# A change to a kernel

A Trainium2 kernel in raw Bass. Each change is traced through the code before it is run; then its result is given, and at the end why.

## The inputs

The reference program's inputs, by name, type and shape:

~~~text
L0_attn_x: float32 [4, 1024, 128]
L0_attn_W_Q: float32 [512, 128]
L0_attn_W_K: float32 [512, 128]
L0_attn_W_V: float32 [512, 128]
L0_attn_W_g_w: float32 [512, 128]
L0_attn_W_g_b: float32 [512]
L0_attn_W_O: float32 [128, 512]
L0_attn_decay_log: float32 [8]
L0_ffn_router_w: float32 [8, 128]
L0_ffn_w1: float32 [8, 256, 128]
L0_ffn_w2: float32 [8, 128, 256]
L1_attn_norm_w: float32 [128]
L1_attn_Win: float32 [128, 256]
L1_attn_b_in: float32 [256]
L1_attn_conv_w: float32 [256, 1, 4]
L1_attn_conv_b: float32 [256]
L1_attn_A: float32 [256, 16, 16]
L1_attn_Bm: float32 [256, 16, 1]
L1_attn_Cm: float32 [256, 1, 16]
L1_attn_Wout: float32 [256, 128]
L1_attn_b_out: float32 [128]
L1_ffn_router_w: float32 [128, 8]
L1_ffn_w1: float32 [8, 128, 512]
L1_ffn_b1: float32 [8, 512]
L1_ffn_w2: float32 [8, 512, 128]
L1_ffn_b2: float32 [8, 128]
L1_ffn_sw1: float32 [128, 512]
L1_ffn_sb1: float32 [512]
L1_ffn_sw2: float32 [512, 128]
L1_ffn_sb2: float32 [128]
~~~

## The kernel

This version passes the check below. Parts that the changes do not touch are left out, as marked.

~~~python
from contextlib import ExitStack
import numpy as np
import concourse.bass as bass
from concourse import mybir
F32 = mybir.dt.float32
U32 = mybir.dt.uint32
ALU = mybir.AluOpType
ACT = mybir.ActivationFunctionType
AX = mybir.AxisListType
P = 128
BATCH, SEQ, D = 4, 1024, 128
CHUNKS = SEQ // P
WIDE = BATCH * P
HEADS, DK = 8, 64
# ... lines 15 to 19 left out
def at(i, per_turn, k):
    return i * per_turn + k
def wide(ap, n=BATCH):
    return ap.rearrange("p (b f) -> p b f", b=n)
class Scope:
    def __init__(self, nc, ctx, name):
        self.nc, self.ctx, self.name = nc, ctx, name
    def sb(self, name, cols, parts=P):
        return self.ctx.enter_context(self.nc.sbuf_tensor(f"{self.name}_{name}", [parts, cols], F32))
    def bank(self, name):
        return self.ctx.enter_context(self.nc.psum_tensor(f"{self.name}_{name}", [P, 512], F32))
    def sem(self, name):
        return self.ctx.enter_context(self.nc.semaphore(f"{self.name}_{name}"))
TILES = BATCH * CHUNKS
EXPERTS = 8
HID0, HID1 = 256, 512
CAPACITY = int(np.ceil(2 * 1.25 * BATCH * SEQ / EXPERTS))
BIG = 3.0e38
GROUP = 2 * P
ROW = D + 1
# ... lines 40 to 50 stand in the diff
        self.mean, self.var, self.vpe, self.rstd, self.mhalf, self.apart, self.wide_var, self.both = (
            S.sb(n, TILES) for n in "mean var vpe rstd mhalf apart wide_var both".split())
    def of_chunk(self, dve, xs, i):
        for b in range(BATCH):
            last = dve.bn_stats(self.stats[:, bass.ds(i * 6 * BATCH + 6 * b, 6)], xs[:, bass.ds(i * WIDE + b * P, P)])
        return last
class Front:
    def __init__(self, S, ident, of, turns=2):
        self.ident, self.of = ident, of
        self.xn = [S.sb(f"xn{k}", WIDE) for k in range(turns)]
        self.turn = [S.bank(f"turn{k}") for k in range(turns)]
        self.filled, self.moments, self.rstd_ready, self.held = (
            S.sem(n) for n in "filled moments rstd_ready held".split())
# ... lines 64 to 68 left out
        for tiles in parts:
# ... lines 70 to 76 left out
        mean, var, vpe, apart = (t[:, tiles] for t in (self.of.mean, self.of.var, self.of.vpe, self.of.apart))
# ... lines 78 to 95 left out
    def transpose(self, pe, i, k):
        pe.wait_ge(self.normal, i + 1)
        for b in range(BATCH):
            mm = pe.transpose(self.turn[k][:, b * P:(b + 1) * P], self.xn[k][:, b * P:(b + 1) * P], self.ident[:, :])
# ... lines 100 to 107 stand in the diff
                                           for n in ("first_row", "weights_at"))
def attention_phase(nc, xs, of, x, wq, wk, wv, wg, bg, wo, decay_all, decay_pair, ident_d, lag_d, causal_d, tpos_d, left_d,
                    queue, results, coming, sorting, table, sorted_rows, router, rank, before,
# ... lines 111 to 119 stand in the diff
        best, next_best, top = (S.sb(n, BATCH) for n in "best next_best top".split())
        count, blocks, until = (S.sb(n, EXPERTS) for n in "count blocks until".split())
# ... lines 122 to 126 left out
        ident, lag, causal, tpos = S.sb("ident", P), S.sb("lag", P), S.sb("causal", P), S.sb("tpos", P)
# ... lines 128 to 149 left out
        front = Front(S, ident, of, 1)
        turn, stp = front.turn[0], S.bank("stp")
# ... lines 152 to 157 left out
        CLEAR, NOTHING = queue_view.shape[1] // CHUNKS, results_view.shape[1] // CHUNKS
        empty = S.sb("empty", CLEAR)
        zero = S.sb("zero", NOTHING)
        v4 = v1[:, :].rearrange("p (b h j) -> p b h j", b=BATCH, h=HEADS)
# ... lines 162 to 168 stand in the diff
        all_regions = sorted_rows[0:EXPERTS * REGION, :].rearrange("(e c p r) f -> c p e (r f)", e=EXPERTS, c=CHUNKS, p=P)
        NTABLES, NWEIGHTS = 8, 5
        LAST = CHUNKS - 1
        def of_pair(t, p):
# ... lines 173 to 179 stand in the diff
                if c == 1:
                    sp.wait_ge(s["loaded"], 16 * NWEIGHTS)
                sp.dma_start(xs[:, c * WIDE:(c + 1) * WIDE].rearrange("p (b f) -> p b f", b=BATCH),
# ... lines 183 to 194 stand in the diff
                for c in range(CHUNKS):
                    sp.dma_start(view[:, c * width:(c + 1) * width], blank[:, :]).then_inc(s["region_cleared"], 16)
            sp.wait_ge(s["region_cleared"], 16 * (3 * CHUNKS + 1))
            sp.wait_ge(s["coming_in"], 16 * len(coming))
        @block.scalar
        def _(act):
# ... lines 201 to 235 left out
            def rows_of(j):
# ... lines 237 to 249 stand in the diff
                    rows_of(i - 1)
                if not (last and p >= PAIRS - AHEAD_PAIRS):
                    evacuated(*target(i, p))
                if p == 1 and not last:
# ... lines 254 to 259 stand in the diff
                act.activation(mask[:, h * P:(h + 1) * P], lag[:, :], ACT.Exp,
# ... lines 261 to 264 left out
            act.activation(kpow[:, :], lg[:, 0:HEADS], ACT.Exp, scale=left[:, 0:1]).then_inc(s["tables"], 1)
            act.activation(gchunk[:, :], lg[:, HEADS:], ACT.Exp, scale=float(P)).then_inc(s["tables"], 1)
            act.wait_ge(s["gmul"], 2)
# ... lines 268 to 277 stand in the diff
            with act.Fori(0, LAST - 3) as k:
# ... lines 279 to 281 left out
            for p in range(1, PAIRS):
# ... lines 283 to 292 stand in the diff
            pool.memset(zero[:, :], 0.0).then_inc(s["zeroed"], 1)
# ... lines 294 to 309 stand in the diff
            def deviations(j):
                pool.wait_ge(s["sort"], at(j, SORT_STEPS, DEVIATING))
                pool.sem_inc(front.held, 1)
# ... lines 313 to 327 stand in the diff
                pool.sem_inc(front.held, 1)
# ... lines 329 to 335 stand in the diff
                pool.sem_inc(s["sent"], 1)
# ... lines 337 to 341 left out
            def step(i, p, last=False, sorts=True, sends=True, lands=True):
                if p == 1 and sorts:
                    deviations(i - 1)
                if not (last and p >= PAIRS - AHEAD_PAIRS):
                    decayed_queries(*target(i, p))
                if p == 1 and sends:
                    rows_kept(i - 2)
                if p == 2 and sends:
                    sent_off(i - 2, range(0, 3))
                if p == 3 and sends:
                    sent_off(i - 2, range(3, 6))
                if p == 0 and lands:
                    sent_off(i - 3, range(6, 8))
                    landed(i - 3)
# ... lines 356 to 362 left out
            step(1, 0, lands=False)
# ... lines 364 to 377 stand in the diff
                step(k + 3, 0)
            for p in range(1, PAIRS):
                step(LAST - 1, p)
            for p in range(PAIRS):
# ... lines 382 to 389 stand in the diff
            pool.wait_ge(s["sorted"], NSORTED * CHUNKS)
        @block.tensor
        def _(pe):
            def token_columns(i):
# ... lines 394 to 436 left out
            def carried(i, p, first):
# ... lines 438 to 441 left out
                for b in range(BATCH):
                    cols = slice(p * WIDE + b * P, p * WIDE + (b + 1) * P)
                    for h in range(2):
                        rows = slice(h * DK, (h + 1) * DK)
# ... lines 446 to 457 stand in the diff
                mm.then_inc(s["sort_mm"], 1)
            def counted(j, bank=stp, within=WITHIN, totals=TOTALS):
                pe.wait_ge(s["sort"], at(j, SORT_STEPS, CHOSEN))
                pe.matmul(bank[:, within], before[:, :], either[:, :], start=True, stop=True)
# ... lines 462 to 468 stand in the diff
                    pe.wait_ge(s["yT"], at(i, 4, p))
# ... lines 470 to 495 left out
            def step(i, p, first=False, last=False, sorts=True, places=True):
                ahead_of = (i, p - 1) if p else (i - 1, PAIRS - 1)
                scores(i, p, first)
                carried(i, p, first)
                if not first and not (last and p):
                    new_state(*ahead_of, sorts, places)
                if not last:
                    keys_turned(i, p, first, sorts)
                ahead = not (last and p >= PAIRS - AHEAD_PAIRS)
                if ahead:
                    queries_keys(*target(i, p))
                if p == 1 and places:
                    if last:
                        pe.wait_ge(s["res"], at(i, 1, 1))
                    else:
                        pe.wait_ge(s["state"], at(i, 4, 5))
                    counted(i - 2)
                if p == 3 and sorts:
                    if last:
                        pe.wait_ge(s["put"], at(i - 2, PLACED, SUMS_READ))
                    else:
                        pe.wait_ge(s["state"], at(i, 4, 7))
                    logits_of(i - 1)
                if not first:
# ... lines 520 to 526 stand in the diff
                values(i, p)
                if ahead:
                    values_gates(*target(i, p))
                if p == 1 and not last:
                    pe.wait_ge(s["yT"], at(i, 4, 2))
                    token_columns(i + 1)
                if p == 2 and sorts:
                    pe.wait_ge(s["yT"], at(i, 4, 3))
                    rows_turned(i - 1)
                if p == 0 and not first:
                    pe.wait_ge(s["state"], at(i, 4, 4))
                    combined(i - 1)
# ... lines 539 to 546 left out
            step(0, 0, first=True, sorts=False, places=False)
# ... lines 548 to 554 stand in the diff
            step(2, 0, places=False)
# ... lines 556 to 576 left out
        def _(dve):
# ... lines 578 to 586 left out
            dve.tensor_tensor(tmp[:, :], tmp[:, :], dl[:, :], ALU.min).then_inc(s["decays"], 1)
# ... lines 588 to 591 left out
            dve.scalar_tensor_tensor(lg[:, :], dl[:, :], 0.0, tmp[:, :], ALU.min, ALU.subtract).then_inc(s["decays"], 1)
# ... lines 593 to 645 left out
                dve.tensor_tensor(apart, mean_even, mean_odd, ALU.subtract).then_inc(s["sort"], 1)
                dve.tensor_tensor(mean, mean_even, mean_odd, ALU.add).then_inc(s["sort"], 1)
                dve.tensor_tensor(var, var_even, var_odd, ALU.add).then_inc(s["sort"], 1)
                after(j, 4)
                dve.scalar_tensor_tensor(apart, apart, 0.25, apart, ALU.mult, ALU.mult).then_inc(s["sort"], 1)
                dve.tensor_scalar(mean, mean, 0.5, None, ALU.mult).then_inc(s["sort"], 1)
                after(j, 6)
                dve.scalar_tensor_tensor(var, var, 1.0 / D, apart, ALU.mult, ALU.add).then_inc(s["sort"], 1)
                after(j, 7)
                dve.tensor_scalar(vpe, var, LN_EPS, None, ALU.add).then_inc(s["sort"], 1)
# ... lines 656 to 659 left out
                dve.tensor_copy(gain[:, :], of.rstd[:, tiles]).then_inc(s["sort"], 1)
# ... lines 661 to 665 left out
                dve.tensor_reduce(best[:, :], by_token(values), AX.X, ALU.max).then_inc(s["sort"], 1)
                after(j, n + 1)
                dve.tensor_tensor(by_expert(eq), by_expert(values), spread(best), ALU.is_equal).then_inc(s["sort"], 1)
                after(j, n + 2)
                dve.tensor_tensor(by_expert(eq), by_expert(eq), RK, ALU.mult).then_inc(s["sort"], 1)
                after(j, n + 3)
                dve.tensor_reduce(top[:, :], by_token(eq), AX.X, ALU.max).then_inc(s["sort"], 1)
                after(j, n + 4)
                dve.tensor_tensor(by_expert(mask), by_expert(eq), spread(top), ALU.is_equal).then_inc(s["sort"], 1)
# ... lines 675 to 678 left out
                dve.tensor_copy(by_expert(logits), bank[:, cols].rearrange("p (b e) -> p e b", b=BATCH)).then_inc(s["sort"], 1)
            def chosen(j):
                after(j, LOGITS_READ)
                largest(j, LOGITS_READ, logits, best, first_mask)
                dve.scalar_tensor_tensor(rest[:, :], first_mask[:, :], -BIG, logits[:, :], ALU.mult, ALU.add
                                         ).then_inc(s["sort"], 1)
# ... lines 685 to 718 stand in the diff
                if not first and not (last and p):
                    kept_state(*ahead_of)
                masked(i, p)
                if p == 1 and not last:
                    dve.wait_ge(front.rstd_ready, 3 if sorts else 2)
# ... lines 724 to 735 stand in the diff
                if p == 1 and sorts:
                    shifts(i - 1)
                if p == 3 and sorts and not last:
                    chosen(i - 1)
# ... lines 740 to 748 left out
            for p in range(1, PAIRS):
                step(0, p, sorts=False, places=False)
                for c in (2 * p, 2 * p + 1):
# ... lines 752 to 758 stand in the diff
                step(1, p, places=False)
# ... lines 760 to 768 left out
            gated(LAST, PAIRS - 1)
# ... lines 770 to 779 stand in the diff
            def tabled(ins):
                done[0] += 1
                ins.then_inc(s["put"], 1)
                dve.wait_ge(s["put"], at(CHUNKS, PLACED, done[0]))
# ... lines 784 to 804 left out
            tabled(dve.tensor_scalar(offset[o, :], offset[o, :], float(EXPERTS * REGION), None, ALU.min))
# ... lines 806 to 815 stand in the diff
    chain(dve.tensor_reduce(best, by_expert(values), AX.X, ALU.max))
# ... lines 817 to 820 left out
def mixture_phase(nc, name, act_fn, W1, W2, ident, table, sorted_rows, results):
    with ExitStack() as ctx:
# ... lines 823 to 841 stand in the diff
        def _(sp):
            with sp.Fori(0, TABLE // BODY) as k:
# ... lines 844 to 850 stand in the diff
        @block.gpsimd
        def _(pool):
            pool.sem_inc(s["sent"], BODY)
            def sent_back(k, q):
                pool.wait_ge(s["outs"], at(k, BODY, q + 3))
                pool.sem_inc(s["held"], 1)
# ... lines 857 to 875 left out
        def _(pe):
            pe.sem_inc(s["hid"], 2)
            pe.sem_inc(s["outp"], 2)
            def turned(k, q):
# ... lines 880 to 886 stand in the diff
                pe.wait_ge(s["cols"], at(k, BODY, q + 3))
# ... lines 888 to 925 left out
        def _(dve):
            dve.sem_inc(s["cols"], 2)
            dve.sem_inc(s["outs"], 2)
            dve.sem_inc(s["rows_read"], BODY)
            def second_weights(k, q):
                e = dve.value_load(table.weights_at[0:1, bass.ds(k * BODY + q, 1)], min_val=0, max_val=(EXPERTS - 1) * HID0)
                dve.wait_ge(s["outp"], at(k, BODY, q + 1))
                dve.tensor_copy(w2[q % 2][:, :], W2[:, bass.ds(e, HID0)]).then_inc(s["w2_in"], 1)
            def columns_of(k, q, ahead=False):
                dve.wait_ge(s["turned"], at(k, BODY, q + 1))
                dve.wait_ge(s["hid"], at(k, BODY, q + 1))
# ... lines 937 to 949 stand in the diff
# ... lines 950 to 961 left out
IN_FLIGHT, KEPT_BACK = 3, 16
class Routing:
    def __init__(self, S, t):
        self.ident, self.before, self.R = S.sb("ident", P), S.sb("before", P), S.sb("router", EXPERTS)
        self.rank, self.place = S.sb("rank", EXPERTS), S.sb("place", EXPERTS)
        self.left, self.tpos = S.sb("left", 1), S.sb("tpos", CAPACITY // P)
        self.loads = [(self.ident, t["ident"]), (self.before, t["before"]), (self.R, t["router1"]),
                      (self.left, t["left"]), (self.tpos, t["tpos"][:, 0:CAPACITY // P])]
def routed_phase(nc, xs, of, queue_in, results, out, routing, w1, w2, b1, b2, sw1, sw2, sb1, sb2):
    with ExitStack() as ctx:
        S = Scope(nc, ctx, "routed")
        HB = HID1 // P
        NE = EXPERTS * TILES
        ident, before, R, left, tpos = routing.ident, routing.before, routing.R, routing.left, routing.tpos
        restart = S.sb("restart", 2 * NE)
        lane, steps = S.sb("lane", 1), S.sb("steps", CAPACITY // P)
        position = S.sb("position", CAPACITY // P)
        second_choice = S.sb("second_choice", SLOTS // P)
        taken = S.sb("taken", EXPERTS)
# ... lines 981 to 983 left out
        XN, XT = S.sb("XN", TILES * ROW), S.sb("XT", CHUNKS * WIDE)
# ... lines 985 to 988 left out
        best, second, w_a, w_b = (S.sb(n, TILES) for n in ("best", "second", "w_a", "w_b"))
        slot_f = S.sb("slot_f", 2 * TILES)
        slot = ctx.enter_context(nc.sbuf_tensor("routed_slot", [P, 2 * TILES], U32))
        target = ctx.enter_context(nc.sbuf_tensor("routed_target", [P, 2 * KEPT_BACK], U32))
# ... lines 993 to 996 left out
        hT = [S.sb(f"hT{k}", HB * WIDE) for k in range(2)]
        xc = [S.sb(f"xc{k}", WIDE) for k in range(2)]
        rows = [S.sb(f"rows{k}", 2 * ROW) for k in range(4)]
        cols = [S.sb(f"cols{k}", GROUP) for k in range(2)]
        outs = [S.sb(f"outs{k}", GROUP) for k in range(KEPT_BACK)]
        back = [XN, XT]
        front = Front(S, ident, of)
        banks = [S.bank(f"hid{k}") for k in range(4)]
        outp = [S.bank(f"outp{k}") for k in range(2)]
# ... lines 1006 to 1010 left out
        written = [S.sem(f"written{k}") for k in range(IN_FLIGHT)]
        shared_loads = [(SW1, sw1), (SW2, sw2), (SB1, sb1), (SB2, sb2)]
        late = [(W1, w1), (W2, w2), (B1, b1), (B2, b2)]
# ... lines 1014 to 1020 stand in the diff
        @block.sync
# ... lines 1022 to 1388 left out
POS = 16
GC = P // POS
GROUPS = D_IN // GC
HALVES = D_IN // P
# ... lines 1393 to 1401 left out
HALF = P // 2
ROWS = [slice(h * HALF, (h + 1) * HALF) for h in range(2)]
SET = 4
SETS = [slice(g, g + SET) for g in range(0, GROUPS, SET)]
# ... lines 1406 to 1409 left out
        self.own, self.ident, self.own_half = S.sb("own", GC), S.sb("ident", P), S.sb("own_half", GC // 2)
# ... lines 1411 to 1423 left out
    def laid(self, pool, q):
        shape = [P, SET, GC // 2, STATES]
        for row, table in ((self.b3, self.ab), (self.c3, self.ac)):
            last = pool.tensor_tensor(row[:, SETS[q], 1:1 + HALF].rearrange("p g (d s) -> p g d s", d=GC // 2),
                                      table[:, SETS[q], 0:STATES].unsqueeze(2).to_broadcast(shape),
                                      self.own_half[:, :].unsqueeze(1).unsqueeze(3).to_broadcast(shape), ALU.mult)
        return last
# ... lines 1431 to 1433 left out
def state_space_phase(nc, xs, of, powers, scratch, sorting, results):
    with ExitStack() as ctx:
        S = Scope(nc, ctx, "ssm")
        PAD = TAPS - 1
        ident, own, NW, WIN, BIN = powers.ident, powers.own, powers.NW, powers.WIN, powers.BIN
# ... lines 1439 to 1447 left out
        hn, hT = ([S.sb(f"{n}{k}", WIDE) for k in range(2)] for n in ("hn", "hT"))
        away, gain, shift = (S.sb(n, TILES) for n in ("away", "gain", "shift"))
        front = Front(S, ident, of, 0)
# ... lines 1451 to 1459 left out
                                      for k in range(AHEAD)] for n in range(4))
# ... lines 1461 to 1468 stand in the diff
        back_in = [S.sem(f"back_in{k}") for k in range(2)]
# ... lines 1470 to 1481 left out
        back = [turn_buf[:, k * CHUNKS * WIDE:(k + 1) * CHUNKS * WIDE] for k in range(2)]
        result_view = results.rearrange("(k b c p) f -> p k c b f", k=2, b=BATCH, p=P)
        ROUND = 16
        def on_act(n):
# ... lines 1486 to 1492 stand in the diff
                if c >= 2:
# ... lines 1494 to 1505 left out
        def _(pool):
            pool.tensor_tensor(b_own[:, :].rearrange("p (g d) -> p g d", g=GROUPS),
                               ab[:, :, STATES:STATES + 1].to_broadcast([P, GROUPS, GC]),
                               own[:, :].unsqueeze(1).to_broadcast([P, GROUPS, GC]), ALU.mult).then_inc(s["zeroed"], 1)
            pool.memset(u[:, :, :, 0:PAD], 0.0).then_inc(s["zeroed"], 1)
            pool.memset(g3[:, :, 0:POS - 1], 0.0).then_inc(s["zeroed"], 1)
# ... lines 1512 to 1528 stand in the diff
            for c in range(CHUNKS):
# ... lines 1530 to 1532 left out
            pool.wait_ge(s["lev_mm"], NT * LEVELS)
            pool.tensor_copy(c3[:, :, REACH:REACH + 1], ac[:, :, STATES:STATES + 1]).then_inc(s["zeroed"], 1)
            for i in range(CHUNKS):
# ... lines 1536 to 1542 stand in the diff
                    pool.wait_ge(s["y_mm"], g - AHEAD + 1)
# ... lines 1544 to 1832 left out
        @block.vector
# ... lines 1834 to 1845 stand in the diff
                dve.scalar_tensor_tensor(away[:, tiles], of.mean[:, tiles], -1.0, of.both[:, tiles], ALU.mult, ALU.mult
# ... lines 1847 to 1863 left out
                    dve.tensor_copy(c3[:, SETS[q], n:2 * n + HALF], src).then_inc(s["lev_c"], 1)
                else:
                    dve.tensor_copy(c3[:, SETS[q], n:2 * n], src[:, :, 0:n])
                    dve.tensor_copy(c3[:, SETS[q], AT_C:AT_C + HALF], src[:, :, n:n + HALF]).then_inc(s["lev_c"], 1)
# ... lines 1868 to 1918 left out
            for g in range(GROUPS):
                if g >= AHEAD:
                    dve.wait_ge(s["y_mm"], g - AHEAD + 1)
                dve.tensor_tensor(channel_form(expO[g % AHEAD], SUPER),
# ... lines 1923 to 1929 stand in the diff
                dve.wait_ge(s["w_mm"], n + 1)
                tiles = by_batch[:, b, 4 * part:4 * part + 4, :]
                dve.tensor_tensor(tiles, wide(pb[n % 2][:, :], 4), tiles, ALU.add).then_inc(s["w_out"], 1)
# ... lines 1933 to 1936 left out
def build(nc, t, out):
    with ExitStack() as ctx:
        xs = ctx.enter_context(nc.sbuf_tensor("xs", [P, CHUNKS * WIDE], F32))
# ... lines 1940 to 1946 stand in the diff
        with ExitStack() as until_spaced:
            powers = Powers(Scope(nc, until_spaced, "powers"), t)
            sorting = Sorting(Scope(nc, until_spaced, "sorting"))
            with ExitStack() as until_mixed:
                M = Scope(nc, until_mixed, "mixture")
                ident, rank, R = M.sb("ident", P), M.sb("rank", EXPERTS * TILES), M.sb("router", EXPERTS)
# ... lines 1953 to 2019 left out
~~~

## The check

Each version is built for the chip and then run in the instruction-level simulator with its race detector on. The run must end, and the outputs must be finite and agree with the reference within bounds. A version can fail by a data race, a semaphore race, a deadlock, NaN or inf, wrong values, a read of memory that it has not written, or a refusal by the build. The simulator fills memory that was never written with NaN and refuses most reads of bytes that still belong to an earlier tile.

## Change 1, to the kernel above

~~~diff
--- before.py
+++ after.py
@@ -40,11 +40,13 @@
 NOWHERE = 4.0 * BATCH * SEQ
 REGION = BATCH * SEQ
 SORTED_ROWS = EXPERTS * REGION + GROUP
+TAGGED = D + 2
 CHOICES = 2 * BATCH
 BLOCKS = 2 * BATCH * SEQ // GROUP + EXPERTS
 TABLE = BLOCKS + 4
+ROWS_MADE, COLUMNS_MADE, SPREAD, SORT_PARTS = 1, 2, 3, 3
 DEVIATING, SHIFTED, LOGITS_READ, CHOSEN, SORT_STEPS = 8, 10, 11, 23, 24
-SUMS_READ, PLACED = 3, 10
+WEIGHED, SUMS_READ, PLACED = 3, 6, 13
 class Statistics:
     def __init__(self, S):
         self.stats = S.sb("stats", 6 * TILES)
@@ -100,8 +102,7 @@
         mm.then_inc(self.turned, 1)
 class Sorting:
     def __init__(self, S):
-        self.place, self.apart = S.sb("place", EXPERTS), S.sb("apart", TILES)
-        self.w_a, self.w_b = S.sb("w_a", TILES), S.sb("w_b", TILES)
+        self.place = S.sb("place", EXPERTS)
 class BlockTable:
     def __init__(self, nc, ctx):
         self.first_row, self.weights_at = (ctx.enter_context(nc.sbuf_tensor(f"blocks_{n}", [P, TABLE], U32))
@@ -111,9 +112,11 @@
                     powers):
     with ExitStack() as ctx:
         S = Scope(nc, ctx, "attn")
-        xr, xrT = S.sb("xr", BATCH * ROW), S.sb("xrT", WIDE)
-        sent_rows = [S.sb(f"sent_rows{k}", BATCH * ROW) for k in range(2)]
-        ids, lane = S.sb("ids", CHOICES), S.sb("lane", 1)
+        xr, xrT = S.sb("xr", WIDE), S.sb("xrT", WIDE)
+        sent_rows = [S.sb(f"sent_rows{k}", BATCH * TAGGED) for k in range(2)]
+        tags, lane = S.sb("tags", 2 * CHOICES), S.sb("lane", 1)
+        apart, odds, whole = (S.sb(n, BATCH) for n in "apart odds whole".split())
+        vacant = S.sb("vacant", 4 * TAGGED)
         gain, shift = S.sb("gain", BATCH), S.sb("shift", BATCH)
         logits, eq, rest, first_mask, second_mask, either, incl, pos, restart = (
             S.sb(n, BATCH * EXPERTS) for n in "logits eq rest first_mask second_mask either incl pos restart".split())
@@ -162,7 +165,9 @@
         st4 = state[:, :].rearrange("p (q b j) -> p q b j", q=PAIRS, b=BATCH)
         NSETUP = 14
         NSORTED = 16 * CHOICES
-        rows4 = lambda t: t[:, 0:BATCH * ROW].rearrange("p (b f) -> p b f", f=ROW)
+        rows4 = lambda t: t[:, 0:BATCH * TAGGED].rearrange("p (b f) -> p b f", f=TAGGED)
+        tag3 = tags[:, :].rearrange("p (n f) -> p n f", f=2)
+        ids = tag3[:, :, 0]
         by_expert = lambda t: t[:, :].rearrange("p (e b) -> p e b", e=EXPERTS)
         by_token = lambda t: t[:, :].rearrange("p (e b) -> p b e", e=EXPERTS)
         LG, WITHIN, TOTALS = (slice(384 + k * 32, 416 + k * 32) for k in range(3))
@@ -173,7 +178,7 @@
             return t[:, p * WIDE:(p + 1) * WIDE]
         def target(i, p):
             return (i, p + AHEAD_PAIRS) if p + AHEAD_PAIRS < PAIRS else (i + 1, p + AHEAD_PAIRS - PAIRS)
-        block = ctx.enter_context(nc.Block())
+        block = ctx.enter_context(nc.Block(no_gpsimd_drain=True))
         @block.sync
         def _(sp):
             for c in range(CHUNKS):
@@ -183,12 +188,12 @@
                              x_view[:, c]).then_inc(s["x_loaded" if c else "first_in"], 16)
             for dst, src in coming:
                 sp.dma_start(dst[:, :], src).then_inc(s["coming_in"], 16)
-            sp.wait_ge(s["zeroed"], 3)
+            sp.wait_ge(s["zeroed"], 5)
             sp.dma_start(sorted_rows[EXPERTS * REGION:, :].rearrange("(p r) f -> p (r f)", p=P),
-                         empty[:, 0:2 * ROW]).then_inc(s["region_cleared"], 16)
+                         vacant[:, 0:2 * TAGGED]).then_inc(s["region_cleared"], 16)
             for c in range(CHUNKS):
                 sp.wait_ge(s["region_cleared"], 16 * (c + 1))
-                sp.dma_start(all_regions[c], empty[:, 0:4 * ROW].unsqueeze(1).to_broadcast([P, EXPERTS, 4 * ROW])
+                sp.dma_start(all_regions[c], vacant[:, :].unsqueeze(1).to_broadcast([P, EXPERTS, 4 * TAGGED])
                              ).then_inc(s["region_cleared"], 16)
             sp.wait_ge(s["region_cleared"], 16 * (CHUNKS + 1))
             for view, blank, width in ((queue_view, empty, CLEAR), (results_view, zero, NOTHING)):
@@ -237,13 +242,16 @@
                 act.wait_ge(s["sort"], at(j, SORT_STEPS, SHIFTED))
                 act.wait_ge(s["taken"], at(j, 3, 1))
                 for b in range(BATCH):
-                    last_row = act.activation(rows4(xr)[:, b, 0:D], xs[:, bass.ds(j * WIDE + b * P, P)], ACT.Identity,
+                    last_row = act.activation(xr[:, b * P:(b + 1) * P], xs[:, bass.ds(j * WIDE + b * P, P)], ACT.Identity,
                                               bias=shift[:, b:b + 1], scale=gain[:, b:b + 1])
                 last_row.then_inc(s["sort_cols"], 1)
             def sorted_columns(j):
                 act.wait_ge(s["sort_mm"], at(j, 3, 1))
                 act.activation(xrT[:, :], turn[:, :], ACT.Copy).then_inc(s["sort_cols"], 1)
-            def step(i, p, last=False, sorts=True):
+            def spread(j):
+                act.wait_ge(s["sort"], at(j, SORT_STEPS, SORT_STEPS))
+                act.activation(odds[:, :], apart[:, :], ACT.Exp).then_inc(s["sort_cols"], 1)
+            def step(i, p, last=False, sorts=True, weighs=True):
                 if not last:
                     weighted_keys(i, p)
                 if p == 2 and sorts:
@@ -254,6 +262,8 @@
                     token_columns(i + 1)
                 if p == 2 and sorts:
                     sorted_columns(i - 1)
+                if p == 0 and weighs:
+                    spread(i - 2)
             token_columns(0)
             act.wait_ge(s["decays"], 4)
             for h in range(HEADS):
@@ -268,10 +278,10 @@
             evacuated(0, 0, first=True)
             evacuated(0, 1)
             act.wait_ge(s["tables"], NSETUP)
-            step(0, 0, sorts=False)
+            step(0, 0, sorts=False, weighs=False)
             for p in range(1, PAIRS):
                 step(0, p, sorts=False)
-            step(1, 0)
+            step(1, 0, weighs=False)
             for p in range(1, PAIRS):
                 step(1, p)
             step(2, 0)
@@ -283,10 +293,10 @@
                 step(LAST - 1, p)
             for p in range(PAIRS):
                 step(LAST, p, True)
+            spread(LAST - 1)
             rows_of(LAST)
             sorted_columns(LAST)
-            act.wait_ge(s["sort"], at(LAST, SORT_STEPS, SORT_STEPS))
-            act.activation(sorting.w_b[:, :], sorting.apart[:, :], ACT.Exp).then_inc(s["decays"], 1)
+            spread(LAST)
         @block.gpsimd
         def _(pool):
             front.inverse_deviation(pool, (slice(0, BATCH),))
@@ -294,16 +304,19 @@
             pool.memset(empty[:, :], NOWHERE).then_inc(s["zeroed"], 1)
             pool.wait_ge(s["zeroed"], 2)
             pool.memset(empty[:, :].rearrange("p (r f) -> p r f", f=ROW)[:, :, 0:D], 0.0).then_inc(s["zeroed"], 1)
+            pool.memset(vacant[:, :], NOWHERE).then_inc(s["zeroed"], 1)
+            pool.wait_ge(s["zeroed"], 4)
+            pool.memset(rows4(vacant)[:, :, 0:D], 0.0).then_inc(s["zeroed"], 1)
             pool.memset(restart[:, :], 1.0).then_inc(s["zeroed"], 1)
-            pool.wait_ge(s["zeroed"], 4)
+            pool.wait_ge(s["zeroed"], 6)
             pool.memset(by_expert(restart)[:, :, 0:1], 0.0)
             pool.memset(ones[:, :], 1.0).then_inc(s["zeroed"], 1)
             pool.wait_ge(s["tables_in"], 16 * NTABLES)
             pool.tensor_scalar(sorting.place[:, :], tpos[:, 0:EXPERTS], -1.0, float(REGION), ALU.add, ALU.mult)
             pool.tensor_scalar(lane[:, :], left[:, :], -1.0, float(P - 1), ALU.mult, ALU.add)
-            pool.tensor_scalar(ids[:, :], tpos[:, 0:CHOICES], -1.0, float(SEQ), ALU.add, ALU.mult).then_inc(s["zeroed"], 1)
-            pool.wait_ge(s["zeroed"], 6)
-            pool.tensor_scalar(ids[:, :], ids[:, :], lane[:, 0:1], None, ALU.add).then_inc(s["zeroed"], 1)
+            pool.tensor_scalar(ids, tpos[:, 0:CHOICES], -1.0, float(SEQ), ALU.add, ALU.mult).then_inc(s["zeroed"], 1)
+            pool.wait_ge(s["zeroed"], 8)
+            pool.tensor_scalar(ids, ids, lane[:, 0:1], None, ALU.add).then_inc(s["zeroed"], 1)
             pool.sem_inc(s["taken"], 1)
             pool.sem_inc(s["sent"], 1)
             pool.wait_ge(s["tables"], NSETUP)
@@ -313,15 +326,18 @@
                 pool.tensor_tensor(of.rstd[:, bass.ds(j * BATCH, BATCH)], of.vpe[:, bass.ds(j * BATCH, BATCH)],
                                    of.mhalf[:, 0:BATCH], ALU.pow).then_inc(s["powed"], 1)
             def rows_kept(j, copies=sent_rows):
-                pool.wait_ge(s["sort_cols"], at(j, 2, 1))
+                pool.wait_ge(s["sort_cols"], at(j, SORT_PARTS, ROWS_MADE))
                 pool.sem_inc(front.held, 1)
                 for k in range(2):
-                    pool.tensor_copy(rows4(copies[k])[:, :, 0:D], rows4(xr)[:, :, 0:D])
-                    pool.tensor_copy(rows4(copies[k])[:, :, D:ROW], ids[:, k * BATCH:(k + 1) * BATCH].unsqueeze(2)
+                    pool.tensor_copy(rows4(copies[k])[:, :, 0:D], wide(xr[:, :]))
+                pool.wait_ge(s["put"], at(j, PLACED, WEIGHED))
+                pool.sem_inc(front.held, 1)
+                for k in range(2):
+                    pool.tensor_copy(rows4(copies[k])[:, :, D:TAGGED], tag3[:, k * BATCH:(k + 1) * BATCH]
                                      ).then_inc(s["taken"], 1)
                 pool.wait_ge(s["taken"], at(j, 3, 3))
                 pool.sem_inc(front.held, 1)
-                pool.tensor_scalar(ids[:, :], ids[:, :], float(P), None, ALU.add).then_inc(s["taken"], 1)
+                pool.tensor_scalar(ids, ids, float(P), None, ALU.add).then_inc(s["taken"], 1)
             def sent_off(j, which, copies=sent_rows, slots=slot):
                 pool.wait_ge(s["put"], at(j, PLACED, PLACED))
                 pool.wait_ge(s["region_cleared"], at(j, 16, 32))
@@ -329,7 +345,7 @@
                 for n in which:
                     k, b = divmod(n, BATCH)
                     pool.indirect_dma_start(sorted_rows, bass.IndirectOffsetOnAxis(slots[:, n:n + 1], 0),
-                                            copies[k][:, b * ROW:(b + 1) * ROW], None,
+                                            copies[k][:, b * TAGGED:(b + 1) * TAGGED], None,
                                             bounds_check=EXPERTS * REGION - 1, oob_is_err=False).then_inc(s["sorted"], 16)
             def landed(j):
                 pool.wait_ge(s["sorted"], at(j, NSORTED, NSORTED))
@@ -364,14 +380,14 @@
             pool.wait_ge(s["coming_in"], 16 * len(coming))
             powers.halved(pool).then_inc(s["zeroed"], 1)
             powers.first_vectors(pool)
-            pool.wait_ge(s["zeroed"], 8)
+            pool.wait_ge(s["zeroed"], 10)
             for p in range(1, PAIRS):
                 step(1, p, sends=False)
                 powers.laid(pool, 2 * p - 2)
                 powers.laid(pool, 2 * p - 1)
             step(2, 0, lands=False)
             powers.laid(pool, 6)
-            powers.laid(pool, 7)
+            powers.laid(pool, 7).then_inc(s["zeroed"], 1)
             with pool.Fori(0, LAST - 3) as k:
                 for p in range(1, PAIRS):
                     step(k + 2, p)
@@ -382,8 +398,8 @@
                 step(LAST, p, True)
             sent_off(LAST - 2, range(6, 8))
             landed(LAST - 2)
+            deviations(LAST)
             rows_kept(LAST - 1)
-            deviations(LAST)
             sent_off(LAST - 1, range(8))
             rows_kept(LAST, [kT[:, k * 2 * WIDE:(k + 1) * 2 * WIDE] for k in range(2)])
             sent_off(LAST, range(8), [kT[:, k * 2 * WIDE:(k + 1) * 2 * WIDE] for k in range(2)], last_slot)
@@ -446,12 +462,12 @@
                         pe.matmul(av[:, h * 512 + b * (DK + 1):h * 512 + (b + 1) * (DK + 1)], qd[rows, cols],
                                   st4[rows, p, b, :], start=(b == 0), stop=False, skip_group_check=True)
             def rows_turned(j):
-                pe.wait_ge(s["sort_cols"], at(j, 2, 1))
+                pe.wait_ge(s["sort_cols"], at(j, SORT_PARTS, ROWS_MADE))
                 for b in range(BATCH):
-                    mm = pe.transpose(turn[:, b * P:(b + 1) * P], xr[:, b * ROW:b * ROW + D], ident[:, :])
+                    mm = pe.transpose(turn[:, b * P:(b + 1) * P], xr[:, b * P:(b + 1) * P], ident[:, :])
                 mm.then_inc(s["sort_mm"], 1)
             def logits_of(j, bank=stp, cols=LG):
-                pe.wait_ge(s["sort_cols"], at(j, 2, 2))
+                pe.wait_ge(s["sort_cols"], at(j, SORT_PARTS, COLUMNS_MADE))
                 for b in range(BATCH):
                     mm = pe.matmul(bank[:, cols.start + b * EXPERTS:cols.start + (b + 1) * EXPERTS],
                                    xrT[:, b * P:(b + 1) * P], router[:, :], start=True, stop=True)
@@ -462,7 +478,7 @@
                 pe.matmul(bank[:, totals], ones[:, :], either[:, :], start=True, stop=True).then_inc(s["sort_mm"], 1)
             def keys_turned(i, p, first, sorts=True):
                 if p == 3 and sorts:
-                    pe.wait_ge(s["sort_cols"], at(i - 1, 2, 2))
+                    pe.wait_ge(s["sort_cols"], at(i - 1, SORT_PARTS, COLUMNS_MADE))
                 elif p == 2:
                     pe.wait_ge(s["xT"], at(i, 1, 2))
                 elif not first:
@@ -520,7 +536,7 @@
                     if last:
                         pe.wait_ge(s["yT"], at(i, 4, p))
                         if p == 3:
-                            pe.wait_ge(s["sort_cols"], at(i - 1, 2, 2))
+                            pe.wait_ge(s["sort_cols"], at(i - 1, SORT_PARTS, COLUMNS_MADE))
                     else:
                         pe.wait_ge(s["kd"], at(i, 4, p + 1))
                     outputs_turned(*ahead_of)
@@ -548,7 +564,7 @@
             for p in range(1, PAIRS):
                 step(0, p, sorts=False, places=False)
             step(1, 0, sorts=False, places=False)
-            pe.wait_ge(s["zeroed"], 5)
+            pe.wait_ge(s["zeroed"], 7)
             pe.wait_ge(s["coming_in"], 16 * len(coming))
             for p in range(1, PAIRS):
                 step(1, p, places=False)
@@ -685,34 +701,42 @@
                 after(j, LOGITS_READ + 6)
                 largest(j, LOGITS_READ + 6, rest, next_best, second_mask)
                 dve.tensor_tensor(either[:, :], first_mask[:, :], second_mask[:, :], ALU.add).then_inc(s["sort"], 1)
-                dve.tensor_tensor(sorting.apart[:, bass.ds(j * BATCH, BATCH)], next_best[:, :], best[:, :], ALU.subtract
-                                  ).then_inc(s["sort"], 1)
+                dve.tensor_tensor(apart[:, :], next_best[:, :], best[:, :], ALU.subtract).then_inc(s["sort"], 1)
+            def after_put(j, n):
+                dve.wait_ge(s["put"], at(j, PLACED, n))
+                dve.sem_inc(front.held, 1)
+            def weights_of(j):
+                dve.wait_ge(s["sort_cols"], at(j, SORT_PARTS, SPREAD))
+                dve.wait_ge(s["taken"], at(j, 3, 1))
+                dve.sem_inc(front.held, 1)
+                dve.tensor_scalar(whole[:, :], odds[:, :], 1.0, None, ALU.add).then_inc(s["put"], 1)
+                after_put(j, 1)
+                dve.reciprocal(tag3[:, 0:BATCH, 1], whole[:, :]).then_inc(s["put"], 1)
+                after_put(j, 2)
+                dve.tensor_tensor(tag3[:, BATCH:, 1], tag3[:, 0:BATCH, 1], odds[:, :], ALU.mult).then_inc(s["put"], 1)
             def placed(j, bank=stp, slots=slot):
-                def after_put(n):
-                    dve.wait_ge(s["put"], at(j, PLACED, n))
-                    dve.sem_inc(front.held, 1)
                 dve.wait_ge(s["sort_mm"], at(j, 3, 3))
                 dve.sem_inc(front.held, 1)
                 dve.tensor_tensor_scan(incl[:, :], restart[:, :], bank[:, TOTALS], 0.0, ALU.mult, ALU.add).then_inc(s["put"], 1)
-                after_put(1)
+                after_put(j, 4)
                 dve.tensor_tensor(pos[:, :], incl[:, :], bank[:, TOTALS], ALU.subtract).then_inc(s["put"], 1)
-                after_put(2)
+                after_put(j, 5)
                 dve.tensor_tensor(pos[:, :], pos[:, :], bank[:, WITHIN], ALU.add).then_inc(s["put"], 1)
-                after_put(3)
+                after_put(j, 6)
                 dve.tensor_tensor(by_expert(pos), by_expert(pos),
                                   sorting.place[:, :].unsqueeze(2).to_broadcast([P, EXPERTS, BATCH]), ALU.add
                                   ).then_inc(s["put"], 1)
-                after_put(4)
+                after_put(j, 7)
                 dve.tensor_tensor(sorting.place[:, :], sorting.place[:, :], by_expert(incl)[:, :, BATCH - 1], ALU.add
                                   ).then_inc(s["put"], 1)
                 dve.tensor_tensor(rest[:, :], pos[:, :], first_mask[:, :], ALU.mult).then_inc(s["put"], 1)
                 dve.tensor_tensor(eq[:, :], pos[:, :], second_mask[:, :], ALU.mult).then_inc(s["put"], 1)
-                after_put(7)
+                after_put(j, 10)
                 dve.tensor_reduce(slot_f[:, 0:BATCH], by_token(rest), AX.X, ALU.add).then_inc(s["put"], 1)
                 dve.tensor_reduce(slot_f[:, BATCH:], by_token(eq), AX.X, ALU.add).then_inc(s["put"], 1)
                 if slots is slot:
                     dve.wait_ge(s["sent"], at(j, 1, 1))
-                after_put(9)
+                after_put(j, 12)
                 dve.tensor_copy(slots[:, :], slot_f[:, :]).then_inc(s["put"], 1)
             def step(i, p, first=False, last=False, sorts=True, places=True):
                 ahead_of = (i, p - 1) if p else (i - 1, PAIRS - 1)
@@ -724,12 +748,13 @@
                     front.normalize(dve, xs, i + 1, 0)
                 if not first:
                     gated(*ahead_of)
-                if p == 1 and places:
-                    placed(i - 2)
                 if p == 3 and sorts:
                     logits_read(i - 1)
                 ahead = not (last and p >= PAIRS - AHEAD_PAIRS)
                 divided(i, p, (lambda k: feature(*target(i, p), k)) if ahead else (lambda k: None))
+                if p == 1 and places:
+                    weights_of(i - 2)
+                    placed(i - 2)
                 if p == 0 and not first:
                     added(i - 1)
                     moments(i - 1)
@@ -752,7 +777,7 @@
                     of.of_chunk(dve, xs, c).then_inc(s["stat"], 1)
             dve.wait_ge(s["stat"], CHUNKS)
             front.moments_of(dve, 2, slice(2 * BATCH, TILES))
-            dve.wait_ge(s["zeroed"], 7)
+            dve.wait_ge(s["zeroed"], 9)
             dve.wait_ge(s["coming_in"], 16 * len(coming))
             step(1, 0)
             for p in range(1, PAIRS):
@@ -770,10 +795,12 @@
             chosen(LAST - 1)
             added(LAST)
             moments(LAST)
+            weights_of(LAST - 1)
             placed(LAST - 1, proj[0])
             shifts(LAST)
             logits_read(LAST, proj[1])
             chosen(LAST)
+            weights_of(LAST)
             placed(LAST, proj[0], last_slot)
             o = slice(0, 1)
             done = [0]
@@ -806,10 +833,6 @@
             dve.tensor_copy(table.first_row[o, :], offset[o, :])
             tabled(dve.tensor_scalar(expert[o, :], expert[o, :], float(EXPERTS - 1), float(HID0), ALU.min, ALU.mult))
             dve.tensor_copy(table.weights_at[o, :], expert[o, :])
-            dve.wait_ge(s["decays"], 5)
-            tabled(dve.tensor_scalar(sorting.w_a[:, :], sorting.w_b[:, :], 1.0, None, ALU.add))
-            tabled(dve.reciprocal(sorting.w_a[:, :], sorting.w_a[:, :]))
-            dve.tensor_tensor(sorting.w_b[:, :], sorting.w_a[:, :], sorting.w_b[:, :], ALU.mult)
 def first_largest(dve, values, rank, best, eq, mask, chain):
     by_expert = lambda t: t.rearrange("p e n -> p n e")
     spread = lambda t: t.unsqueeze(1).to_broadcast([P, EXPERTS, TILES])
@@ -823,19 +846,20 @@
         S = Scope(nc, ctx, name)
         HB = HID0 // P
         BODY = 4
-        rows = [S.sb(f"rows{k}", 2 * ROW) for k in range(BODY)]
+        rows = [S.sb(f"rows{k}", 2 * TAGGED) for k in range(BODY)]
         cols = [S.sb(f"cols{k}", GROUP) for k in range(2)]
         w1, w2 = ([S.sb(f"{n}{k}", HID0) for k in range(2)] for n in ("w1", "w2"))
         hT = [S.sb(f"hT{k}", HB * GROUP) for k in range(2)]
         outs = [S.sb(f"outs{k}", GROUP) for k in range(BODY)]
-        index = S.sb("index", 2 * BODY)
+        tags = S.sb("tags", 4 * BODY)
         target = ctx.enter_context(nc.sbuf_tensor(f"{name}_target", [P, 2 * BODY], U32))
         turn, hid, outp = ([S.bank(f"{n}{k}") for k in range(2)] for n in ("turn", "hid", "outp"))
         s = {n: S.sem(n) for n in ("rows_read turned cols hid act outp outs w1_in w2_in sent held").split()}
         fetched, written = ([S.sem(f"{n}{k}") for k in range(BODY)] for n in ("fetched", "written"))
-        by_row = lambda t: t[:, :].rearrange("p (j f) -> p j f", f=ROW)
+        by_row = lambda t: t[:, :].rearrange("p (j f) -> p j f", f=TAGGED)
+        tag4 = tags[:, :].rearrange("p (q j f) -> p q j f", q=BODY, f=2)
         assert BLOCKS % BODY == 0 and TABLE % BODY == 0
-        block = ctx.enter_context(nc.Block())
+        block = ctx.enter_context(nc.Block(no_gpsimd_drain=True))
         def later(k, q, n):
             return k + (q + n) // BODY, (q + n) % BODY
         @block.sync
@@ -844,7 +868,7 @@
                 for q in range(BODY):
                     first = sp.value_load(table.first_row[0:1, bass.ds(k * BODY + q, 1)], min_val=0, max_val=EXPERTS * REGION)
                     sp.wait_ge(s["rows_read"], at(k, BODY, q + 1))
-                    sp.dma_start(by_row(rows[q]), sorted_rows[bass.ds(first, GROUP), :].rearrange("(j p) f -> p j f", p=P)
+                    sp.dma_start(by_row(rows[q]), sorted_rows[bass.ds(first, GROUP), :].rearrange("(p j) f -> p j f", p=P)
                                  ).then_inc(fetched[q], 16)
             for q in range(BODY):
                 sp.wait_ge(fetched[q], 16 * TABLE // BODY)
@@ -880,7 +904,7 @@
                 pe.wait_ge(fetched[q], at(k, 16, 16))
                 pe.wait_ge(s["cols"], at(k, BODY, q + 1))
                 for j in range(2):
-                    mm = pe.transpose(turn[q % 2][:, j * P:(j + 1) * P], rows[q][:, j * ROW:j * ROW + D], ident[:, :])
+                    mm = pe.transpose(turn[q % 2][:, j * P:(j + 1) * P], rows[q][:, j * TAGGED:j * TAGGED + D], ident[:, :])
                 mm.then_inc(s["turned"], 1)
             def hidden_of(k, q):
                 pe.wait_ge(s["w1_in"], at(k, BODY, q + 1))
@@ -937,13 +961,16 @@
                 if not ahead:
                     dve.wait_ge(s["outs"], at(k, BODY, q - 1))
                 dve.tensor_copy(cols[q % 2][:, :], turn[q % 2][:, 0:GROUP]).then_inc(s["cols"], 1)
-                dve.tensor_copy(index[:, 2 * q:2 * q + 2].unsqueeze(2), by_row(rows[q])[:, :, D:ROW]).then_inc(s["rows_read"], 1)
+                dve.tensor_copy(tag4[:, q], by_row(rows[q])[:, :, D:TAGGED]).then_inc(s["rows_read"], 1)
             def kept_of(k, q):
                 dve.wait_ge(s["outp"], at(k, BODY, q + 3))
                 dve.wait_ge(s["sent"], at(k, BODY, q + 1))
                 dve.wait_ge(s["rows_read"], at(k, BODY, q + 1 + BODY))
-                dve.tensor_copy(target[:, 2 * q:2 * q + 2], index[:, 2 * q:2 * q + 2])
-                dve.tensor_copy(outs[q][:, :], outp[q % 2][:, 0:GROUP]).then_inc(s["outs"], 1)
+                dve.tensor_copy(target[:, 2 * q:2 * q + 2], tag4[:, q, :, 0])
+                for j in range(2):
+                    kept = dve.tensor_scalar(outs[q][:, j * P:(j + 1) * P], outp[q % 2][:, j * P:(j + 1) * P],
+                                             tag4[:, q, j, 1:2], None, ALU.mult)
+                kept.then_inc(s["outs"], 1)
             second_weights(0, 0)
             second_weights(0, 1)
             columns_of(0, 0, True)
@@ -1014,7 +1041,7 @@
         by_tile = lambda t: t.rearrange("p (e n) -> p e n", e=EXPERTS)
         by_chunk = lambda t: t.rearrange("p (e b c) -> p b e c", e=EXPERTS, b=BATCH)
         by_row = lambda t: t.rearrange("p (n f) -> p n f", f=ROW)
-        block = ctx.enter_context(nc.Block())
+        block = ctx.enter_context(nc.Block(no_gpsimd_drain=True))
         out_view = out.rearrange("b (c p) f -> p c b f", p=P)
         result_view = results.rearrange("(k b c p) f -> p k c b f", k=2, b=BATCH, p=P)
         second_in = [(fetched[c % 4], 16 * (GROUPS_OUT // 4 + c // 4 + 1)) for c in range(CHUNKS)]
@@ -1461,8 +1488,8 @@
         h4 = H[:, :].rearrange("p (g b s) -> p g b s", g=GROUPS, b=BATCH)
         tw = TW[:, :].rearrange("p (g n) -> p g n", g=GROUPS)
         g3 = gsb[:, :].rearrange("p (g n) -> p g n", g=GROUPS)
-        s = {n: S.sem(n) for n in ("mixed stat wide_var lev_mm lev_b lev_c g_mm g_out "
-                                   "windows zeroed scalars hn hn_turned hT u_mm u v0 conv kept biased "
+        s = {n: S.sem(n) for n in ("added deviating lev_mm lev_b lev_c g_mm g_out "
+                                   "windows zeroed scalars hn hn_turned hT u_mm u v0 conv kept "
                                    "turn turn_act turn_dve expB xT xW x_mm x_out "
                                    "scan scanned square squared_b squared_c expO expT y_mm y_out "
                                    "w_mm w_out").split()}
@@ -1486,7 +1513,7 @@
             return n % 2 == 0
         def copies(n):
             return n // 2 + 1
-        block = ctx.enter_context(nc.Block())
+        block = ctx.enter_context(nc.Block(no_gpsimd_drain=True))
         @block.sync
         def _(sp):
             for c in range(CHUNKS):
@@ -1512,17 +1539,14 @@
             pool.memset(h4[:, :, :, 0:1], 0.0).then_inc(s["zeroed"], 1)
             def mixed(c):
                 pool.wait_ge(back_in[c % 2], 32 * (c // 2 + 1))
-                tiles, chunk = slice(c * BATCH, (c + 1) * BATCH), slice(c * WIDE, (c + 1) * WIDE)
-                for k, weight in enumerate((sorting.w_a, sorting.w_b)):
-                    pool.tensor_tensor(wide(back[k][:, chunk]), wide(back[k][:, chunk]),
-                                       weight[:, tiles].unsqueeze(2).to_broadcast([P, BATCH, P]), ALU.mult
-                                       ).then_inc(s["mixed"], 1)
+                chunk = slice(c * WIDE, (c + 1) * WIDE)
                 for k in range(2):
-                    pool.wait_ge(s["mixed"], 4 * c + 2 + k)
-                    pool.tensor_tensor(xs[:, chunk], xs[:, chunk], back[k][:, chunk], ALU.add).then_inc(s["mixed"], 1)
+                    if k:
+                        pool.wait_ge(s["added"], 2 * c + 1)
+                    pool.tensor_tensor(xs[:, chunk], xs[:, chunk], back[k][:, chunk], ALU.add).then_inc(s["added"], 1)
             def deviations(c):
                 tiles = slice(c * BATCH, (c + 1) * BATCH)
-                pool.wait_ge(s["wide_var"], c + 1)
+                pool.wait_ge(s["deviating"], 2 * c + 2)
                 pool.tensor_tensor(of.both[:, tiles], of.wide_var[:, tiles], of.mhalf[:, tiles], ALU.pow)
                 front.power(pool, c, tiles)
             mixed(0)
@@ -1536,7 +1560,7 @@
                 xc = xs[:, i * WIDE:(i + 1) * WIDE]
                 pool.wait_ge(s["kept"], i + 1)
                 pool.tensor_tensor(wide(xc), wide(xc), BOUT[:, :].unsqueeze(1).to_broadcast([P, BATCH, D]),
-                                   ALU.add).then_inc(s["biased"], 1)
+                                   ALU.add).then_inc(s["added"], 1)
             pool.wait_ge(s["windows"], 16 * (GC + 1))
             for g in range(GROUPS):
                 if g >= AHEAD:
@@ -1834,12 +1858,12 @@
         def _(dve):
             def stated(c):
                 tiles = slice(c * BATCH, (c + 1) * BATCH)
-                dve.wait_ge(s["mixed"], 4 * c + 4)
-                of.of_chunk(dve, xs, c).then_inc(s["stat"], 1)
-                dve.wait_ge(s["stat"], c + 1)
+                dve.wait_ge(s["added"], 2 * c + 2)
+                of.of_chunk(dve, xs, c).then_inc(s["deviating"], 1)
+                dve.wait_ge(s["deviating"], 2 * c + 1)
                 front.moments_of(dve, c, tiles)
                 dve.tensor_scalar(of.wide_var[:, tiles], of.var[:, tiles], 1.0 + RMS_EPS, RMS_EPS * LN_EPS, ALU.mult,
-                                  ALU.add).then_inc(s["wide_var"], 1)
+                                  ALU.add).then_inc(s["deviating"], 1)
             def scaled_means(c):
                 tiles = slice(c * BATCH, (c + 1) * BATCH)
                 dve.wait_ge(front.rstd_ready, c + 1)
@@ -1923,7 +1947,7 @@
                                   expanded(c3[:, g, 1:1 + REACH].rearrange("p (n s) -> p n s", n=SUPER)),
                                   own_block(SUPER), ALU.mult).then_inc(s["expO"], 1)
             turns(2, third_turn)
-            dve.wait_ge(s["biased"], CHUNKS)
+            dve.wait_ge(s["added"], 3 * CHUNKS)
             by_batch = xs[:, :].rearrange("p (c b f) -> p b c f", b=BATCH, f=P)
             for n in range(2 * BATCH):
                 b, part = n // 2, n % 2
@@ -1940,7 +1964,7 @@
         of = Statistics(Scope(nc, ctx, "norm"))
         queue_in = nc.dram_tensor("queue_in", (SLOTS, ROW), F32, kind="Internal").ap()
         results = nc.dram_tensor("results", (2 * BATCH * SEQ, D), F32, kind="Internal").ap()
-        sorted_rows = nc.dram_tensor("sorted_rows", (SORTED_ROWS, ROW), F32, kind="Internal").ap()
+        sorted_rows = nc.dram_tensor("sorted_rows", (SORTED_ROWS, TAGGED), F32, kind="Internal").ap()
         mixed = nc.dram_tensor("mixed", (2 * BATCH * SEQ, D), F32, kind="Internal").ap()
         scratch = nc.dram_tensor("responses", (GC * GROUPS * (POS - 1 + REACH),), F32, kind="Internal").ap()
         routing = Routing(Scope(nc, ctx, "routing"), t)
~~~

### Trace

1. The hunks, in order.
 - Constants: TAGGED = 130, SORT_PARTS 3, PLACED 10 to 13, SUMS_READ = 6.
 - Sorting loses apart, w_a and w_b.
 - attn: xr loses its tag column; tags, apart, odds, whole and vacant are added; sent_rows widen; `ids` becomes a stride-2 view.
 - Blocks take `no_gpsimd_drain=True`.
 - sync: `zeroed` 3 to 5, and vacant replaces empty for the regions.
 - act: `spread` adds a third `sort_cols` increment per chunk.
 - pool: memsets, `zeroed` counts, `rows_kept`, and the order at the tail.
 - pe: `sort_cols` per-turn 3, `zeroed` 7.
 - dve: `weights_of`, `after_put`, and `placed` moved after `divided`.
 - mixture: the row layout becomes "(p j)", and a scaled copy from PSUM is made.
 - ssm: the mixing products go; `added` and `deviating` replace the old semaphores.
 - build: sorted_rows is 130 wide.

2. `zeroed` by increment. Pool: the wait for 2 follows empty, so zero=1 and empty=2. Then empty's zero part=3, vacant=4 (wait 4), vacant's zero part=5, restart=6 (wait 6), ones=7, ids=8 (wait 8), ids plus lane=9, `powers.halved`=10 (wait 10), and laid(7)=11. The sync wait for 5 covers vacant. PE waits 7 for ones. DVE waits 9 for ids. `pool.wait_ge(s["zeroed"], 6)` precedes the restart column memset, and the ones increment follows that memset on the same queue, as before. Could the increments of 3 and 4 complete out of order? They are on one engine, and the old code already had such neighbours. The Trainium skill's GPSIMD page says cores start N+1 without a barrier, but an instruction completes only when all eight finish, so in-order completion holds per core. The counts agree.

3. vacant: 4*130 = 520 columns. `rows4(vacant)` takes 0:BATCH*TAGGED = 520 and gives 4 rows, with 0:128 zeroed and tag columns 128 and 129 left at NOWHERE. all_regions: REGION 4096 rows = 8 chunks*128*4 rows, so (r f) is 520 and matches. The tail GROUP is 256 rows = 128*2, 260 columns: `vacant[:, 0:2 * TAGGED]`. The weight of an empty row is 4*4096, finite, and such rows have an out-of-bounds id, so they are dropped by the store's bounds check.

4. `sort_cols` per chunk j: rows_of 1, sorted_columns 2, spread 3. Act order: in step(i, p), rows_of(i-1) and sorted_columns(i-1) come at p=2, and spread(i-2) at p=0. Step(2,0) gives spread(0); step(1,2) gave rows_of(0), columns(0). Then step(2,2) gives rows_of(1). The order is rows0, cols0, spread0, rows1. At the end, step(LAST,0) gives spread(LAST-2) and step(LAST,2) gives rows and columns of LAST-1; then come spread(LAST-1), rows, columns and spread of LAST. Consistent. The loop part `step(k+3,0)` on act lies in left-out lines 279-281, with weighs defaulting to True, so spread(k+1) follows.

5. Does spread(j) wait on something later? It waits for `sort` at 24(j+1): chosen(j) is DVE step(j+1,3), before DVE step(j+2,0). Act at step(j+2,0) therefore blocks until an earlier DVE step, and no cycle forms. apart is rewritten by chosen(j+1), at DVE step(j+2,3). weights_of(j) runs at DVE step(j+2,1) and waits spread j, so apart has been read before the rewrite. odds is rewritten by spread(j+1), which waits on sort of chosen(j+1), after weights_of(j) on DVE. Its reads complete before those later increments because `after_put(j, 2)` and the later placed waits reach put 13j+12.

6. The `sort` increments per chunk: either then apart is still the 24th, and CHOSEN=23 is either.

7. `put` per chunk: whole 1, reciprocal 2, product 3, incl 4, pos 5, pos 6, pos 7, place 8, rest 9, eq 10, reduce 11, 12, slot 13. after_put 4, 5, 6, 7, 10 and 12 match, and PLACED=13. SUMS_READ=6 is when WITHIN has been read. The table's `tabled` uses at(CHUNKS, PLACED, n), so all 8 chunks give 104 first. The tail calls weights_of and placed for LAST-1 and for LAST. In the tail, weights_of(LAST-1) needs spread(LAST-1), which needs chosen(LAST-1) printed above it, and `taken` at 3(LAST-1)+1.

8. `taken`: the initial sem_inc gives 1, and each rows_kept adds 2 copies plus 1 ids update. After j chunks it is 3j+1, so weights_of(j) waits until rows_kept(j-1) ended. rows_kept(j-1) is pool step(j+1,1), and it waits on `put` at 13(j-1)+3 in DVE step(j+1,1). Act's rows_of(j) waits for the same 3j+1. This is step(j+1,2) on act, and DVE's divided at (j+1,1) may need act progress. Pool now blocks at rows_kept(i-2) in step(i,1) until weights_of(i-2), which comes after `divided(i,1)` on DVE. Does DVE's divided(i,1) need pool output issued after rows_kept? Pool step order: deviations(i-1) at p==1, then decayed_queries(target(i,1)), then rows_kept. The feature(target) work for (i,1) therefore precedes the block. DVE's later wait on front.rstd_ready at p==1 concerns `normalize` with an earlier `power`. No cycle appears in the printed lines.

9. Could DVE at (i,1) before weights_of need anything else? masked, normalize, gated, divided are unchanged. weights_of needs act spread(i-2), act step(i,0), which runs after `evacuated` there. placed(i-2) needs `counted(i-2)` on PE at (i,1), which is gated by `state` at 4i+5 and precedes values(i,1) and values_gates. Previously placed preceded divided; now it follows. The PE order in (i,1) after counted continues with outputs_turned, values and so on, waiting on DVE's gated and kept lines, not on put until p==3 or unseen lines. PSUM stp: new_state(i,1) writes its bank in PE step(i,2). That bank is also read by placed via TOTALS and WITHIN. Is PE held until placed read it? In the passing code placed precedes divided, and `divided` likely signals a semaphore that PE waits on.

10. Following that: `counted` waits `state` 4i+5, a DVE or other increment in step (i,0) to (i,1); logits_of waits `state` 4i+7 at p==3 when not last, and `put` at SUMS_READ when last. In non-last steps, state 4i+7 comes from kept_state(i,1) in DVE step(i,2) (state 4i+5 being kept_state of the previous pair, at the head of step (i,1)), which follows placed(i-2) on the DVE queue. So the later LG write is ordered after placed even in its new place. Scores of (i,2) on PE write a bank whose identity is in left-out lines; logits and sums share stp with state products, columns 384 up. new_state's wait is left out. State 4i+5 ordering counted after kept_state(i,0) means stp's state columns were read first; new_state(i,1) in PE step(i,2) would write stp after counted. Its unseen wait takes sorts and places as arguments, which suggests a `put` SUMS_READ wait by name, so the changed constant would follow.

11. rows_kept: tag3 pieces [P,4,2] copy into D:TAGGED. The ids update waits taken 3j+3, both copies. Reuse of sent_rows: rows_kept(j) at (j+2,1) follows landed(j-1) at (j+2,0). The first copy of sent_rows now runs before the put wait. In the tail, `deviations(LAST)` precedes rows_kept(LAST-1): DVE's moments(LAST) precedes weights_of(LAST-1), so the swap avoids a cycle, and shifts(LAST) after placed finds its rstd. For rows_kept(LAST-1), landed(LAST-2) precedes it.

12. xr reuse: rows_of(j+1) waits taken 3(j+1)+1, after both copies. PE reading xr is covered by sort_mm on act's own sorted_columns.

13. Mixture: "(p j) f" places row 2p+j on partition p, matched by the tags of the same rows and the out targets, as outs are token-partitioned by p through transpose. tag4 [P,4,2,2]; `tag4[:, q]` is [P,2,2] and matches. kept_of reads tag4 of group q after rows_read at k,q+1+BODY; initial BODY plus copies orders it. The next overwrite of tag4[q] is on DVE, by columns_of(k+1,q), later than the outs increment of kept_of(k,q); columns_of waits `outs`, at 4k'+q-1, that is group count before. With outs initially 2, columns_of(k+1,q) waits 4(k+1)+q-1, while kept_of(k,q) raises outs to 2+4k+q+1 = 4k+q+3 = 4(k+1)+q-1. Closed exactly. The first ahead columns read nothing older. The two tensor_scalars write disjoint halves, with the increment on the second, and the scalar is SBUF with a PSUM input, legal on VectorE.

14. ssm: `added` per chunk is 2, 16 total, then biased adds 8 to 24 = 3*CHUNKS. mixed(c) waits 2c+1 between its adds; stated(c) waits 2c+2. The k=0 add of chunk c+1 cannot mask, pool is in order. `deviating`: stat at 2c+1, wide at 2c+2. moments_of has its own semaphore. Are removed `stat`, `mixed`, `biased`, `wide_var` used elsewhere unseen? Nothing printed does so.

15. `no_gpsimd_drain=True` drops the exit drain. Pool's last work per block is awaited: attn waits `sorted` for DMAs; laid(7) gained an increment, yet powers are read in ssm. The barrier between blocks remains presumed; laid's completion is covered by pool's later waits, though a detector needs a chain. laid(7)'s increment to 11 has no printed wait. Pool's following completion increments carry it, and DVE waits put-linked `sort_cols`/`taken` values after it.

16. Space grows: tags 16, vacant 520, sent_rows +8, odds and so on 12 columns, minus w_a, w_b, apart 96 and xr 4, about 1.8 KiB in attn; total not formable.

17. Riskiest is `placed` moved behind divided with stp shared, closed by state 4i+7 and SUMS_READ. No fault is established; the forecast is a pass, with the drain removal and unseen PE waits as the remainder.

Verdict before the run: it passes the check (chance of passing: 66 in 100).

### Result

The version failed with a data race.

~~~text
RaceCondition: Single-core race (core 0)
WRITE(moe0_w11) without proper synchronization with prior op WRITE(attn_tags) which is Pool instruction #176, but this WRITE is only synchronized with Pool instructions through #175.
Prior Instruction I-968 :  PL TensorScalarPtr out=[dt.float32@attn_tags_set:[[16, 128], [2, 8]]] in=[dt.float32@attn_tags_set:[[16, 128], [2, 8]], 128] op0=AluOpType.add reverse0=False op1=AluOpType.bypass reverse1=False apply_transpose=False is_tensor_scalar_addr=False is_scalar_tensor_tensor=False is_tensor_tensor_scan=False negate_second_output=False  update:S[attn_taken]++1
Current Instruction I-4107 : ACT Activation out=[dt.float32@moe0_w11_set:[[256, 128], [1, 256]]] in=[dt.float32@mixture_W1_set:R[Activation_tmp_4105][[2048, 128], [1, 256]], 0, 1, 0] func=ActivationFunctionType.Copy  update:S[moe0_w1_in]++1
~~~

## Trying a fix

The message pairs an Activation copy into `moe0_w11`, in the next phase, with Pool's #176, a `TensorScalarPtr` that adds the immediate 128 to `attn_tags` at step 2 and increments `attn_taken`. That is the last line of `rows_kept`, for `LAST`. `taken` starts at 1 and gains 3 per chunk, so this increment makes it 25. The highest printed waits are 22, in `rows_of(LAST)` and `weights_of(LAST)`, and 24, in `rows_kept(LAST)`; the last covers the tag copies, up to #175. The closing wait on `sorted` counts DMAs that do not depend on #176. `Block(no_gpsimd_drain=True)` in the attention phase removed the drain that used to cover it, against step 15. Pool can wait for 25 before leaving. A wait at its end keeps the change; restoring the drain would not.

~~~diff
--- before.py
+++ after.py
@@ -404,4 +404,5 @@
             rows_kept(LAST, [kT[:, k * 2 * WIDE:(k + 1) * 2 * WIDE] for k in range(2)])
             sent_off(LAST, range(8), [kT[:, k * 2 * WIDE:(k + 1) * 2 * WIDE] for k in range(2)], last_slot)
+            pool.wait_ge(s["taken"], at(CHUNKS, 3, 1))
             pool.wait_ge(s["sorted"], NSORTED * CHUNKS)
         @block.tensor
~~~

`at(CHUNKS, 3, 1)` is 25: one initial increment and three from each of eight `rows_kept` calls, all issued earlier on Pool, so the wait can be met and orders #176 before the block ends. It adds no memory. The message stands at the start of the mixture phase, so attention's own orderings seem sound. The remaining risk is a similar unawaited last Pool instruction in left-out lines of the mixture, routed or state-space blocks, or a wrong value that the race hid. Chance of passing: 72 in 100.

The patched version passed the check.

The run confirms the missing wait: with 25 awaited on Pool, the race is gone and no second fault shows. The patched version was not run on a chip. The patch cures the fault by ordering the last `ids` update before the block ends. It keeps every part of the change, and the added wait stands just before the one that Pool already had for its DMAs. The other drainless blocks needed no edit for this check.

## Why change 1 failed

The rule is that a wait orders only the work whose increments it needs and what is ordered before that work, and that the last use of a released tensor must be ordered before the next write to its bytes. It rests on the kernel's own semaphores. Before the change, plain `nc.Block()` protected the update, likely by draining Pool on exit.

Harm on a chip is unclear. By the Trainium skill's GPSIMD Engine Reference, an instruction completes only when all eight cores are done, and the wait on `sorted` does not ask for that; but the last of its DMAs are issued after the update, so a collision seems unlikely.

The trace in hindsight. Step 15 went wrong. It saw that `no_gpsimd_drain=True` drops the exit drain, then went on with "Pool's last work per block is awaited: attn waits `sorted`". Step 8 had the formula 3j+1 but did not take it past the last chunk to look for a wait on the result. The printed waits on `taken` could be listed before the run.

Step 15 also leaned on later Pool work and on DVE's waits to cover `laid(7)`. Later waits on `taken` do that for `laid(7)`, but nothing printed does so for the last `ids` update, which has no later compute increment on Pool in that block.

Step 16 also miscounted: it left out the 8 columns of the removed `ids`, and put the 96 columns dropped from `Sorting` under attn.

Step 10 is off by one pair: with `state` at 4i+5 from `kept_state(i,0)` at the head of DVE step (i,1), 4i+7 comes from `kept_state(i,2)` at the head of step (i,3), not from `kept_state(i,1)` in step (i,2). Its conclusion stands, since that is later still on the DVE queue. Step 11's cycle is not shown either: nothing printed before `weights_of(LAST - 1)` on DVE waits for `deviations(LAST)`, so the old order would not have closed one in the printed lines.

To carry over. When a block's exit drain is switched off, list the last reads and writes by that engine of each tensor released at the block's end or used again after it, and find for each an explicit drain or a wait that needs its completion, by its own increment or by that of a later compute instruction on the same engine; a wait on later DMAs that do not themselves depend on it does not count.
